# A change to a kernel

A Trainium2 kernel in raw Bass for eight cores. Each change is traced through the code before it is run; then its result is given, and at the end why.

## The inputs

From the reference program:

~~~python
kernel_name = 'mk_rec_standalone_d1_rec_r8_43b0fc'
~~~

The reference program's inputs, by name, type and shape, before any split over the cores:

~~~text
r_dense: float32 [2048, 13]
r_sparse_idx: int32 [2048, 26]
L0_rec_bias: float32 [1, 1]
L0_rec_emb_tables: float32 [26, 12500, 64]
L0_rec_lin_tables: float32 [26, 12500]
L0_rec_Wd: float32 [13, 64]
L0_rec_Wld: float32 [13, 1]
L0_rec_bld: float32 [1]
L0_rec_W1: float32 [1728, 1024]
L0_rec_W2: float32 [1024, 512]
L0_rec_W3: float32 [512, 256]
L0_rec_Wout: float32 [256, 1]
~~~

## The kernel

This version passes the check below.

~~~python
from contextlib import ExitStack
import concourse.bass as bass
from concourse import mybir
F32 = mybir.dt.float32
F32R = mybir.dt.float32r
I32 = mybir.dt.int32
BF16 = mybir.dt.bfloat16
ALU = mybir.AluOpType
ACT = mybir.ActivationFunctionType
AX = mybir.AxisListType
P = 128
CORES = 8
BATCH, FEATURES, VOCAB, DIM, ND = 2048 // CORES, 26, 12500, 64, 13
H1, H2, H3 = 1024, 512, 256
TILES = BATCH // P
ROW = DIM + 1
AUG = ND + 2
FPC = P // DIM
CHUNKS = FEATURES // FPC
PAIR = FPC * ROW
EMB = slice(1, 1 + P)
STEPS = TILES * CHUNKS
BANK = 512
HALVES = H1 // BANK
K2, K3 = H1 // P, H2 // P
PIECE = 2 * P
Q1, Q2 = H1 // PIECE, H2 // PIECE
XRING = 4
STAGES = 4
EARLY = 3
BLOCKS = [(0, 4), (4, 8), (8, 12), (12, 13)]
NB = len(BLOCKS)
PARTS = NB + 1
S_HIDDEN1 = CHUNKS
S_LAYER2 = CHUNKS + 1
S_FM = CHUNKS + 2
S_RELU2 = S_LAYER2 + K2
S_LAYER3 = S_RELU2 + 1
FM_SUM, FM_Y = 2, 4
def deepfm(nc, table, idx, dense_t, dense_w, w1, w2, w3, w_out, out):
    with ExitStack() as ctx:
        def sb(name, shape, dt):
            return ctx.enter_context(nc.sbuf_tensor(name, shape, dt))
        def sem(name):
            return ctx.enter_context(nc.semaphore(name))
        w0_sb = sb("w0_sb", [DIM, H1], F32)
        w1_hi, w1_lo = sb("w1_hi", [P, CHUNKS, H1], F32R), sb("w1_lo", [P, CHUNKS, H1], F32R)
        stage = sb("stage", [P, STAGES, H1], F32)
        w2_sb = sb("w2_sb", [P, K2, H2], F32)
        w3_sb = sb("w3_sb", [P, K3, H3], F32)
        wo = sb("wo", [P, H3], F32)
        raw_idx = sb("raw_idx", [P, TILES, FEATURES], I32)
        feature = sb("feature", [P, TILES, FEATURES], I32)
        table_of = sb("table_of", [P, TILES, FEATURES], F32)
        held_idx = sb("held_idx", [P, TILES, FEATURES], F32)
        rows = sb("rows", [P, TILES, FEATURES], I32)
        emb = sb("emb", [P, TILES, CHUNKS, PAIR], F32)
        ident = sb("ident", [P, P], F32)
        dense = sb("dense", [AUG, BATCH], F32)
        dw = sb("dw", [AUG, P + 1], F32)
        xd = sb("xd", [DIM, BATCH], F32)
        x_hi, x_lo = sb("x_hi", [P, XRING, P], F32R), sb("x_lo", [P, XRING, P], F32R)
        hidden1 = sb("hidden1", [P, TILES, H1], F32)
        hidden2 = sb("hidden2", [P, TILES, H2], F32)
        products = sb("products", [P, H3], F32)
        h1_t = sb("h1_t", [P, TILES, K2, P], F32)
        h2_t = sb("h2_t", [P, TILES, K3, P], F32)
        junk = sb("junk", [P, BANK], BF16)
        part = sb("part", [P, PARTS + 1, PAIR], F32)
        sum_pair = sb("sum_pair", [P, PAIR], F32)
        sum_e = sb("sum_e", [P, DIM], F32)
        linear = sb("linear", [P, TILES], F32)
        sq_parts = sb("sq_parts", [P, TILES, PARTS], F32)
        sq = sb("sq", [P, TILES], F32)
        sum_sq = sb("sum_sq", [P, TILES], F32)
        shallow = sb("shallow", [P, TILES], F32)
        deep = sb("deep", [P, TILES], F32)
        y = sb("y", [P, TILES], F32)
        acc1 = ctx.enter_context(nc.psum_tensor("acc1", [P, TILES, HALVES, BANK], F32))
        late = ctx.enter_context(nc.psum_tensor("late", [P, 2, BANK], F32))
        acc2, acc3 = late[:, 0, :], late[:, 1, :]
        tp = ctx.enter_context(nc.psum_tensor("tp", [P, 2, BANK], F32))
        tpd = tp[:, 1, :]
        s_idx, s_dense, s_wo = sem("idx_landed"), sem("dense_landed"), sem("wo_landed")
        s_w0, s_w2, s_w3 = sem("w0_landed"), sem("w2_landed"), sem("w3_landed")
        s_w1 = [sem(f"w1_landed{c}") for c in range(CHUNKS)]
        s_feature, s_ident, s_zero = sem("feature_numbered"), sem("ident_ready"), sem("part_zeroed")
        s_calc, s_rows = sem("rows_chain"), sem("rows_ready")
        s_chunk = [sem(f"chunk_landed{s}") for s in range(STEPS)]
        s_demb, s_xd, s_dpart = sem("dense_embedded"), sem("xd_ready"), sem("dense_sums_copied")
        s_t, s_xhi, s_xlo, s_xused = sem("transposed"), sem("x_hi_ready"), sem("x_lo_ready"), sem("x_used")
        s_whp, s_whi, s_wlo = sem("w1_hi_in_psum"), sem("w1_hi_ready"), sem("w1_lo_ready")
        s_sq, s_sums, s_fm = sem("squares_done"), sem("block_sums"), sem("fm_chain")
        s_l1, s_r1a, s_r1v = sem("l1_done"), sem("relu1_act"), sem("relu1_dve")
        s_t1, s_h1a, s_h1v = sem("h1_transposed"), sem("h1_copied_act"), sem("h1_copied_dve")
        s_l2, s_r2a, s_r2v = sem("l2_done"), sem("relu2_act"), sem("relu2_dve")
        s_t2, s_h2a, s_h2v = sem("h2_transposed"), sem("h2_copied_act"), sem("h2_copied_dve")
        s_shallow = sem("shallow_chain")
        s_l3, s_deep, s_y, s_out = sem("l3_done"), sem("deep_ready"), sem("y_ready"), sem("out_landed")
        def piece1_t(t, q):
            if t == 0:
                return acc1[:, 0, q // 2, (q % 2) * PIECE:(q % 2 + 1) * PIECE]
            return tp[:, q, 0:PIECE] if q < 2 else acc1[:, 0, q - 2, 0:PIECE]
        def piece2_t(t, r):
            return acc1[:, 0, r, 0:PIECE] if t == 0 else tp[:, r, 0:PIECE]
        def acc2_half(t, r):
            if t == 0:
                return acc2[:, r * PIECE:(r + 1) * PIECE]
            return (acc2 if r == 0 else acc3)[:, 0:PIECE]
        def acc3_of(t):
            return acc3[:, 0:H3] if t == 0 else acc1[:, 1, 0, 0:H3]
        def rounded(c):
            banks = acc1[:, 1, :, :] if c % 2 == 0 else late[:, :, :]
            return banks.rearrange("p h n -> p (h n)")
        def square_count(t, b):
            return TILES + (NB + 1) * t + b + 1
        def step_done(s):
            t, c = divmod(s, CHUNKS)
            if c == CHUNKS - 1:
                return s_l1, HALVES * (t + 1)
            return s_xused, s - t + 1
        block = ctx.enter_context(nc.Block())
        @block.sync
        def _(sp):
            sp.dma_start(raw_idx[:, :, :], idx.rearrange("(p t) f -> p t f", t=TILES)).then_inc(s_idx, 16)
            sp.dma_start(w0_sb[:, :], w1[0:DIM, :]).then_inc(s_w0, 16)
            w1_chunks = w1[DIM:, :].rearrange("(c p) n -> c p n", p=P)
            for c in range(CHUNKS):
                if c >= STAGES:
                    sp.wait_ge(s_whi, c - STAGES + 1)
                    sp.wait_ge(s_wlo, c - STAGES + 1)
                sp.dma_start(stage[:, c % STAGES, :], w1_chunks[c]).then_inc(s_w1[c], 16)
            sp.dma_start(w2_sb[:, :, :], w2.rearrange("(k p) n -> p k n", p=P)).then_inc(s_w2, 16)
            sp.dma_start(w3_sb[:, :, :], w3.rearrange("(k p) n -> p k n", p=P)).then_inc(s_w3, 16)
            sp.dma_start(wo[:, :], w_out.to_broadcast([P, H3])).then_inc(s_wo, 16)
            sp.wait_ge(s_y, TILES)
            sp.dma_start(out.rearrange("(p t) o -> p (t o)", t=TILES), y[:, :]).then_inc(s_out, 16)
            sp.wait_ge(s_out, 16)
        @block.gpsimd
        def _(pool):
            pool.iota(feature[:, :, :], pattern=[[0, TILES], [1, FEATURES]], base=0,
                      channel_multiplier=0).then_inc(s_feature, 1)
            pool.memset(ident[:, :], 0.0).then_inc(s_ident, 1)
            pool.wait_ge(s_ident, 1)
            pool.affine_select(out=ident[:, :], in_=ident[:, :], compare_op=ALU.not_equal, fill=1.0, base=0,
                               pattern=[[-1, P]], channel_multiplier=1).then_inc(s_ident, 1)
            pool.wait_ge(s_rows, 1)
            for s in range(STEPS):
                t, c = divmod(s, CHUNKS)
                for f in range(FPC):
                    row = rows[:, t, FPC * c + f:FPC * c + f + 1]
                    pool.indirect_dma_start(
                        out=emb[:, t, c, f * ROW:(f + 1) * ROW], out_offset=None, in_=table[:, :],
                        in_offset=bass.IndirectOffsetOnAxis(ap=row, axis=0)).then_inc(s_chunk[s], 16)
        @block.scalar
        def _(act):
            act.dma_start(dw[:, :], dense_w).then_inc(s_dense, 16)
            act.dma_start(dense[:, :], dense_t).then_inc(s_dense, 16)
            def square(before, x, total):
                if before > 0:
                    act.wait_ge(s_sq, before)
                shape = junk[:, 0:x.free_size()]
                if len(x.shape) == 3:
                    shape = shape.rearrange("p (c d) -> p c d", d=x.shape[2])
                nc.scalar.activation(shape, x, ACT.Square, accum_out=total).then_inc(s_sq, 1)
            def dense_squares():
                act.wait_ge(s_dpart, 1)
                for t in range(TILES):
                    square(t, part[:, t * PARTS, ROW:ROW + DIM], sq_parts[:, t, NB:NB + 1])
            def x_step(s):
                act.wait_ge(s_t, s + 1)
                if s >= XRING:
                    act.wait_ge(*step_done(s - XRING))
                nc.scalar.activation(x_hi[:, s % XRING, :], tp[:, s % 2, 0:P], ACT.Copy).then_inc(s_xhi, 1)
            def split_weights(c):
                act.wait_ge(s_w1[c], 16)
                if c >= 2:
                    act.wait_ge(s_wlo, c - 1)
                nc.scalar.activation(rounded(c).bitcast(F32R), stage[:, c % STAGES, :], ACT.Copy).then_inc(s_whp, 1)
                nc.scalar.activation(w1_hi[:, c, :], stage[:, c % STAGES, :], ACT.Copy).then_inc(s_whi, 1)
            def block_squares(s):
                t, c = divmod(s, CHUNKS)
                for b, (c0, c1) in enumerate(BLOCKS):
                    if c == c1 - 1:
                        for cc in range(c0, c1):
                            act.wait_ge(s_chunk[t * CHUNKS + cc], 16 * FPC)
                        square(square_count(t, b) - 1, emb[:, t, c0:c1, EMB], sq_parts[:, t, b:b + 1])
            def relu1(t):
                act.wait_ge(s_l1, HALVES * t + 1)
                for q in range(Q1 // 2):
                    nc.scalar.activation(hidden1[:, t, q * PIECE:(q + 1) * PIECE],
                                         acc1[:, t, 0, q * PIECE:(q + 1) * PIECE], ACT.Relu).then_inc(s_r1a, 1)
            def copy1(t):
                for q in range(Q1 // 2):
                    act.wait_ge(s_t1, Q1 * t + (Q1 // 2 if t == 0 else q + 1))
                    nc.scalar.activation(h1_t[:, t, 2 * q:2 * q + 2, :],
                                         piece1_t(t, q).rearrange("p (k n) -> p k n", n=P),
                                         ACT.Copy).then_inc(s_h1a, 1)
            def relu2(t):
                act.wait_ge(s_l2, 1 if t == 0 else 2)
                nc.scalar.activation(hidden2[:, t, 0:PIECE], acc2_half(t, 0), ACT.Relu).then_inc(s_r2a, 1)
            def copy2(t):
                act.wait_ge(s_t2, Q2 * t + 1)
                nc.scalar.activation(h2_t[:, t, 0:2, :], piece2_t(t, 0).rearrange("p (k n) -> p k n", n=P),
                                     ACT.Copy).then_inc(s_h2a, 1)
            def sum_squares(t):
                act.wait_ge(s_fm, FM_SUM * t + 2)
                square(square_count(t, NB) - 1, sum_e[:, :], sum_sq[:, t:t + 1])
            act.wait_ge(s_demb, 1)
            nc.scalar.activation(xd[:, :], tpd[0:DIM, 0:BATCH], ACT.Copy).then_inc(s_xd, 1)
            split_weights(0)
            dense_squares()
            for c in range(1, EARLY):
                split_weights(c)
            for s in range(STEPS):
                x_step(s)
                if s + EARLY < CHUNKS:
                    split_weights(s + EARLY)
                if s == S_HIDDEN1:
                    relu1(0)
                    copy1(0)
                if s == S_RELU2:
                    relu2(0)
                    copy2(0)
                block_squares(s)
                if s == S_FM:
                    sum_squares(0)
            relu1(1)
            copy1(1)
            sum_squares(1)
            relu2(1)
            copy2(1)
        @block.vector
        def _(dve):
            def number_rows():
                nc.vector.scalar_tensor_tensor(table_of[:, :, :], raw_idx[:, :, :], 0.0, feature[:, :, :],
                                               ALU.is_lt, ALU.add).then_inc(s_calc, 1)
                nc.vector.tensor_scalar(held_idx[:, :, :], raw_idx[:, :, :], float(VOCAB - 1), float(-VOCAB), ALU.min,
                                        ALU.max).then_inc(s_calc, 1)
                dve.wait_ge(s_calc, 2)
                nc.vector.scalar_tensor_tensor(rows[:, :, :], table_of[:, :, :], float(VOCAB), held_idx[:, :, :],
                                               ALU.mult, ALU.add).then_inc(s_rows, 1)
            def rest(lo, whole, hi):
                return nc.vector.tensor_tensor(lo, whole, hi, ALU.subtract)
            def split_weights(c):
                dve.wait_ge(s_whp, c + 1)
                rest(w1_lo[:, c, :], stage[:, c % STAGES, :], rounded(c)).then_inc(s_wlo, 1)
            def x_step(s):
                dve.wait_ge(s_xhi, s + 1)
                rest(x_lo[:, s % XRING, :], tp[:, s % 2, 0:P],
                     x_hi[:, s % XRING, :].bitcast(F32)).then_inc(s_xlo, 1)
            def block_sums(s):
                t, c = divmod(s, CHUNKS)
                for b, (c0, c1) in enumerate(BLOCKS):
                    if c == c1 - 1:
                        for cc in range(c0, c1):
                            dve.wait_ge(s_chunk[t * CHUNKS + cc], 16 * FPC)
                        if t > 0:
                            dve.wait_ge(s_fm, FM_SUM * t)
                        nc.vector.tensor_reduce(part[:, 1 + b, :], emb[:, t, c0:c1, :].rearrange("p c d -> p d c"),
                                                AX.X, ALU.add).then_inc(s_sums, 1)
            def relu1(t):
                dve.wait_ge(s_l1, HALVES * t + 2)
                for q in range(Q1 // 2, Q1):
                    at = (q - Q1 // 2) * PIECE
                    nc.vector.tensor_scalar_max(hidden1[:, t, q * PIECE:(q + 1) * PIECE],
                                                acc1[:, t, 1, at:at + PIECE], 0.0).then_inc(s_r1v, 1)
            def copy1(t):
                for q in range(Q1 // 2, Q1):
                    dve.wait_ge(s_t1, Q1 * t + (Q1 if t == 0 else q + 1))
                    nc.vector.tensor_copy(h1_t[:, t, 2 * q:2 * q + 2, :],
                                          piece1_t(t, q).rearrange("p (k n) -> p k n", n=P)).then_inc(s_h1v, 1)
            def relu2(t):
                if t == 0:
                    dve.wait_ge(s_r2a, 1)
                else:
                    dve.wait_ge(s_l2, 3)
                nc.vector.tensor_scalar_max(hidden2[:, t, PIECE:2 * PIECE], acc2_half(t, 1), 0.0).then_inc(s_r2v, 1)
            def copy2(t):
                dve.wait_ge(s_t2, Q2 * t + 2)
                nc.vector.tensor_copy(h2_t[:, t, 2:4, :],
                                      piece2_t(t, 1).rearrange("p (k n) -> p k n", n=P)).then_inc(s_h2v, 1)
            def fm_sums(t):
                dve.wait_ge(s_sums, NB * (t + 1))
                dve.wait_ge(s_zero, 1)
                if t > 0:
                    dve.wait_ge(s_shallow, FM_Y * t)
                nc.vector.tensor_reduce(sum_pair[:, :], part[:, t:t + PARTS, :].rearrange("p n d -> p d n"),
                                        AX.X, ALU.add).then_inc(s_fm, 1)
                dve.wait_ge(s_fm, FM_SUM * t + 1)
                if t > 0:
                    dve.wait_ge(s_sq, square_count(0, NB))
                nc.vector.tensor_tensor(sum_e[:, :], sum_pair[:, 1:1 + DIM], sum_pair[:, ROW:ROW + DIM],
                                        ALU.add).then_inc(s_fm, 1)
            def fm_out(t):
                at = slice(t, t + 1)
                dve.wait_ge(s_sq, square_count(t, NB))
                nc.vector.tensor_reduce(sq[:, at], sq_parts[:, t, :], AX.X, ALU.add).then_inc(s_shallow, 1)
                nc.vector.tensor_tensor(linear[:, at], sum_pair[:, 0:1], sum_pair[:, PAIR - 1:PAIR],
                                        ALU.add).then_inc(s_shallow, 1)
                dve.wait_ge(s_shallow, FM_Y * t + 2)
                nc.vector.tensor_tensor(sq[:, at], sum_sq[:, at], sq[:, at], ALU.subtract).then_inc(s_shallow, 1)
                dve.wait_ge(s_shallow, FM_Y * t + 3)
                nc.vector.scalar_tensor_tensor(shallow[:, at], sq[:, at], 0.5, linear[:, at], ALU.mult,
                                               ALU.add).then_inc(s_shallow, 1)
            def layer4(t):
                dve.wait_ge(s_l3, t + 1)
                if t == 0:
                    dve.wait_ge(s_wo, 16)
                else:
                    dve.wait_ge(s_deep, t)
                nc.vector.scalar_tensor_tensor(products[:, :], acc3_of(t), 0.0, wo[:, :], ALU.max, ALU.mult,
                                               accum_out=deep[:, t:t + 1]).then_inc(s_deep, 1)
                dve.wait_ge(s_deep, t + 1)
                dve.wait_ge(s_shallow, FM_Y * (t + 1))
                nc.vector.tensor_tensor(y[:, t:t + 1], deep[:, t:t + 1], shallow[:, t:t + 1],
                                        ALU.add).then_inc(s_y, 1)
            nc.vector.memset(part[:, 0:PARTS + 1:PARTS, 0:ROW], 0.0).then_inc(s_zero, 1)
            dve.wait_ge(s_feature, 1)
            dve.wait_ge(s_idx, 16)
            number_rows()
            dve.wait_ge(s_xd, 1)
            nc.vector.tensor_copy(
                part[:, 0:PARTS + 1:PARTS, ROW:PAIR],
                tpd[:, BATCH:BATCH + TILES * ROW].rearrange("p (t d) -> p t d", d=ROW)).then_inc(s_dpart, 1)
            for c in range(EARLY):
                split_weights(c)
            for s in range(STEPS):
                x_step(s)
                if s + EARLY < CHUNKS:
                    split_weights(s + EARLY)
                if s == S_HIDDEN1:
                    relu1(0)
                    copy1(0)
                if s == S_RELU2:
                    relu2(0)
                    copy2(0)
                if s == S_LAYER3 + 1:
                    layer4(0)
                block_sums(s)
                if s == S_FM - 1:
                    fm_sums(0)
                if s == S_FM + 1:
                    fm_out(0)
            relu1(1)
            copy1(1)
            fm_sums(1)
            fm_out(1)
            relu2(1)
            copy2(1)
            layer4(1)
        @block.tensor
        def _(pe):
            def embed_dense():
                pe.wait_ge(s_dense, 32)
                nc.tensor.matmul(tpd[0:DIM, 0:BATCH], dw[:, 0:DIM], dense[:, :], start=True, stop=True)
                for t in range(TILES):
                    at = BATCH + t * ROW
                    last = nc.tensor.matmul(tpd[:, at:at + ROW], dense[:, t * P:(t + 1) * P], dw[:, DIM:P + 1],
                                            start=True, stop=True)
                last.then_inc(s_demb, 1)
            def dense_products(t):
                for half in range(HALVES):
                    nc.tensor.matmul(acc1[:, t, half, :], xd[:, t * P:(t + 1) * P],
                                     w0_sb[:, half * BANK:(half + 1) * BANK], start=True, stop=False,
                                     skip_group_check=True)
            def transpose_chunk(s):
                t, c = divmod(s, CHUNKS)
                pe.wait_ge(s_chunk[s], 16 * FPC)
                if s == 1:
                    pe.wait_ge(s_dpart, 1)
                if s >= 2:
                    pe.wait_ge(s_xlo, s - 1)
                nc.tensor.transpose(tp[:, s % 2, 0:P], emb[:, t, c, EMB], ident[:, :]).then_inc(s_t, 1)
            def chunk_product(s, x, w, half, stop=False):
                t, c = divmod(s, CHUNKS)
                return nc.tensor.matmul(acc1[:, t, half, :], x[:, s % XRING, :],
                                        w[:, c, half * BANK:(half + 1) * BANK],
                                        start=False, stop=stop, skip_group_check=True)
            def step(s):
                for half in range(HALVES):
                    chunk_product(s, x_hi, w1_hi, half)
                beside(s)
                transpose_chunk(s + 1)
                if s < CHUNKS:
                    pe.wait_ge(s_wlo, s + 1)
                for half in range(HALVES):
                    chunk_product(s, x_hi, w1_lo, half)
                pe.wait_ge(s_xlo, s + 1)
                for half in range(HALVES):
                    last = chunk_product(s, x_lo, w1_hi, half)
                last.then_inc(s_xused, 1)
            def last_step(s):
                if s < CHUNKS:
                    pe.wait_ge(s_wlo, s + 1)
                for half in range(HALVES):
                    for w in (w1_hi, w1_lo):
                        chunk_product(s, x_hi, w, half)
                    if half == 0:
                        if s + 1 < STEPS:
                            transpose_chunk(s + 1)
                        pe.wait_ge(s_xlo, s + 1)
                    chunk_product(s, x_lo, w1_hi, half, True).then_inc(s_l1, 1)
            def transpose1(t, q):
                if t == 0:
                    pe.wait_ge(s_r1a, Q1 // 2)
                    pe.wait_ge(s_r1v, Q1 // 2)
                elif q < Q1 // 2:
                    pe.wait_ge(s_r1a, Q1 // 2 * t + q + 1)
                else:
                    pe.wait_ge(s_r1v, Q1 // 2 * t + q - Q1 // 2 + 1)
                    pe.wait_ge(s_h2a, 1)
                    pe.wait_ge(s_h2v, 1)
                for k in range(2):
                    at = q * PIECE + k * P
                    last = nc.tensor.transpose(piece1_t(t, q)[:, k * P:(k + 1) * P], hidden1[:, t, at:at + P],
                                               ident[:, :])
                last.then_inc(s_t1, 1)
            def h1_ready(t, k):
                q = k // 2
                if q < Q1 // 2:
                    pe.wait_ge(s_h1a, Q1 // 2 * t + q + 1)
                else:
                    pe.wait_ge(s_h1v, Q1 // 2 * t + q - Q1 // 2 + 1)
            def layer2_first(k):
                h1_ready(0, k)
                if k == 0:
                    pe.wait_ge(s_w2, 16)
                last = nc.tensor.matmul(acc2[:, :], h1_t[:, 0, k, :], w2_sb[:, k, :], start=k == 0, stop=k == K2 - 1)
                if k == K2 - 1:
                    last.then_inc(s_l2, 1)
            def layer2_second(r):
                for k in range(K2):
                    h1_ready(1, k)
                    last = nc.tensor.matmul(acc2_half(1, r), h1_t[:, 1, k, :],
                                            w2_sb[:, k, r * PIECE:(r + 1) * PIECE], start=k == 0, stop=k == K2 - 1)
                last.then_inc(s_l2, 1)
            def transpose2(t, r):
                if r == 0:
                    pe.wait_ge(s_r2a, t + 1)
                else:
                    pe.wait_ge(s_r2v, t + 1)
                for k in range(2):
                    at = r * PIECE + k * P
                    last = nc.tensor.transpose(piece2_t(t, r)[:, k * P:(k + 1) * P], hidden2[:, t, at:at + P],
                                               ident[:, :])
                last.then_inc(s_t2, 1)
            def layer3(t, r):
                if r == 0:
                    pe.wait_ge(s_h2a, t + 1)
                else:
                    pe.wait_ge(s_h2v, t + 1)
                if t == 0 and r == 0:
                    pe.wait_ge(s_w3, 16)
                for k in (2 * r, 2 * r + 1):
                    last = nc.tensor.matmul(acc3_of(t), h2_t[:, t, k, :], w3_sb[:, k, :], start=k == 0,
                                            stop=k == K3 - 1)
                if r == Q2 - 1:
                    last.then_inc(s_l3, 1)
            def beside(s):
                if s == S_HIDDEN1:
                    for q in range(Q1):
                        transpose1(0, q)
                if S_LAYER2 <= s < S_LAYER2 + K2:
                    layer2_first(s - S_LAYER2)
                if s == S_RELU2:
                    for r in range(Q2):
                        transpose2(0, r)
                if s == S_LAYER3:
                    for r in range(Q2):
                        layer3(0, r)
            embed_dense()
            pe.wait_ge(s_w0, 16)
            pe.wait_ge(s_xd, 1)
            dense_products(0)
            pe.wait_ge(s_ident, 2)
            transpose_chunk(0)
            for s in range(STEPS):
                if s == CHUNKS:
                    dense_products(1)
                pe.wait_ge(s_xhi, s + 1)
                if s < CHUNKS:
                    pe.wait_ge(s_whi, s + 1)
                if s % CHUNKS == CHUNKS - 1:
                    last_step(s)
                else:
                    step(s)
            for q in range(Q1):
                transpose1(1, q)
            pe.wait_ge(s_deep, 1)
            layer2_second(0)
            layer2_second(1)
            transpose2(1, 0)
            transpose2(1, 1)
            layer3(1, 0)
            layer3(1, 1)
def kernel(**inputs):
    import numpy as np
    import concourse.bacc as bacc
    from concourse.bass_utils import run_bass_kernel_spmd as run
    a = {k: np.asarray(v) for k, v in inputs.items()}
    emb, lin = a["L0_rec_emb_tables"], a["L0_rec_lin_tables"]
    table = np.empty((FEATURES, VOCAB, ROW), np.float32)
    table[0::2, :, 0], table[0::2, :, 1:] = lin[0::2], emb[0::2]
    table[1::2, :, :DIM], table[1::2, :, DIM] = emb[1::2], lin[1::2]
    table = table.reshape(-1, ROW)
    ones = np.ones((CORES * BATCH, AUG - ND), np.float32)
    x = np.concatenate([a["r_dense"], ones], axis=1).reshape(CORES, P, TILES, AUG)
    dense_t = x.transpose(0, 3, 2, 1).reshape(CORES, AUG, BATCH)
    dense_w = np.zeros((AUG, 2 * DIM + 1), np.float32)
    dense_w[:ND, 0:DIM] = a["L0_rec_Wd"]
    dense_w[:ND, DIM:2 * DIM] = a["L0_rec_Wd"]
    dense_w[:ND, 2 * DIM:] = a["L0_rec_Wld"]
    dense_w[ND, 2 * DIM] = a["L0_rec_bld"][0]
    dense_w[ND + 1, 2 * DIM] = a["L0_rec_bias"][0, 0]
    idx = a["r_sparse_idx"].reshape(CORES, BATCH, FEATURES)
    shared = {"dense_w": dense_w, "w1": a["L0_rec_W1"], "w2": a["L0_rec_W2"], "w3": a["L0_rec_W3"],
              "w_out": a["L0_rec_Wout"].reshape(1, H3)}
    cores = [{k: np.ascontiguousarray(v) for k, v in
              {"table": table, "idx": idx[i], "dense_t": dense_t[i], **shared}.items()} for i in range(CORES)]
    nc = bacc.Bacc("TRN2", target_bir_lowering=False, num_devices=CORES)
    args = [nc.dram_tensor(k, v.shape, mybir.dt.from_np(v.dtype), kind="ExternalInput").ap()
            for k, v in cores[0].items()]
    out = nc.dram_tensor("y_out", (BATCH, 1), F32, kind="ExternalOutput").ap()
    deepfm(nc, *args, out)
    results = run(nc, cores, core_ids=list(range(CORES))).results
    return np.concatenate([r["y_out"] for r in results], axis=0)
~~~

## The check

Each version is built for the chip and then run in the instruction-level simulator with its race detector on. The run must end, and the outputs must be finite and agree with the reference within bounds. A version can fail by a data race, a semaphore race, a deadlock, NaN or inf, wrong values, a read of memory that it has not written, or a refusal by the build. The simulator fills memory that was never written with NaN and refuses most reads of bytes that still belong to an earlier tile.

## Change 1, to the kernel above

~~~diff
--- before.py
+++ after.py
@@ -28,14 +28,18 @@
 XRING = 4
 STAGES = 4
 EARLY = 3
+SLOTS = 14
+UNITS_W2, UNIT_W3, UNITS = CHUNKS, CHUNKS + 4, CHUNKS + 5
 BLOCKS = [(0, 4), (4, 8), (8, 12), (12, 13)]
 NB = len(BLOCKS)
 PARTS = NB + 1
 S_HIDDEN1 = CHUNKS
-S_LAYER2 = CHUNKS + 1
+S_LAYER2 = CHUNKS + 2
 S_FM = CHUNKS + 2
 S_RELU2 = S_LAYER2 + K2
 S_LAYER3 = S_RELU2 + 1
+SPLIT_WITH = {n - EARLY: n for n in range(EARLY, SLOTS)}
+SPLIT_WITH.update({CHUNKS + 1 + n - SLOTS: n for n in range(SLOTS, UNITS)})
 FM_SUM, FM_Y = 2, 4
 def deepfm(nc, table, idx, dense_t, dense_w, w1, w2, w3, w_out, out):
     with ExitStack() as ctx:
@@ -44,10 +48,8 @@
         def sem(name):
             return ctx.enter_context(nc.semaphore(name))
         w0_sb = sb("w0_sb", [DIM, H1], F32)
-        w1_hi, w1_lo = sb("w1_hi", [P, CHUNKS, H1], F32R), sb("w1_lo", [P, CHUNKS, H1], F32R)
+        w_hi, w_lo = sb("w_hi", [P, SLOTS, H1], F32R), sb("w_lo", [P, SLOTS, H1], F32R)
         stage = sb("stage", [P, STAGES, H1], F32)
-        w2_sb = sb("w2_sb", [P, K2, H2], F32)
-        w3_sb = sb("w3_sb", [P, K3, H3], F32)
         wo = sb("wo", [P, H3], F32)
         raw_idx = sb("raw_idx", [P, TILES, FEATURES], I32)
         feature = sb("feature", [P, TILES, FEATURES], I32)
@@ -63,8 +65,8 @@
         hidden1 = sb("hidden1", [P, TILES, H1], F32)
         hidden2 = sb("hidden2", [P, TILES, H2], F32)
         products = sb("products", [P, H3], F32)
-        h1_t = sb("h1_t", [P, TILES, K2, P], F32)
-        h2_t = sb("h2_t", [P, TILES, K3, P], F32)
+        h1_hi, h1_lo = sb("h1_hi", [P, K2, P], F32R), sb("h1_lo", [P, K2, P], F32R)
+        h2_hi, h2_lo = sb("h2_hi", [P, K3, P], F32R), sb("h2_lo", [P, K3, P], F32R)
         junk = sb("junk", [P, BANK], BF16)
         part = sb("part", [P, PARTS + 1, PAIR], F32)
         sum_pair = sb("sum_pair", [P, PAIR], F32)
@@ -82,25 +84,29 @@
         tp = ctx.enter_context(nc.psum_tensor("tp", [P, 2, BANK], F32))
         tpd = tp[:, 1, :]
         s_idx, s_dense, s_wo = sem("idx_landed"), sem("dense_landed"), sem("wo_landed")
-        s_w0, s_w2, s_w3 = sem("w0_landed"), sem("w2_landed"), sem("w3_landed")
-        s_w1 = [sem(f"w1_landed{c}") for c in range(CHUNKS)]
+        s_w0 = sem("w0_landed")
+        s_w = [sem(f"w_landed{n}") for n in range(UNITS)]
         s_feature, s_ident, s_zero = sem("feature_numbered"), sem("ident_ready"), sem("part_zeroed")
         s_calc, s_rows = sem("rows_chain"), sem("rows_ready")
         s_chunk = [sem(f"chunk_landed{s}") for s in range(STEPS)]
         s_demb, s_xd, s_dpart = sem("dense_embedded"), sem("xd_ready"), sem("dense_sums_copied")
         s_t, s_xhi, s_xlo, s_xused = sem("transposed"), sem("x_hi_ready"), sem("x_lo_ready"), sem("x_used")
-        s_whp, s_whi, s_wlo = sem("w1_hi_in_psum"), sem("w1_hi_ready"), sem("w1_lo_ready")
+        s_whp, s_whi, s_wlo = sem("w_hi_in_psum"), sem("w_hi_ready"), sem("w_lo_ready")
         s_sq, s_sums, s_fm = sem("squares_done"), sem("block_sums"), sem("fm_chain")
         s_l1, s_r1a, s_r1v = sem("l1_done"), sem("relu1_act"), sem("relu1_dve")
-        s_t1, s_h1a, s_h1v = sem("h1_transposed"), sem("h1_copied_act"), sem("h1_copied_dve")
+        s_t1, s_h1hi, s_h1lo = sem("h1_transposed"), sem("h1_hi_ready"), sem("h1_lo_ready")
         s_l2, s_r2a, s_r2v = sem("l2_done"), sem("relu2_act"), sem("relu2_dve")
-        s_t2, s_h2a, s_h2v = sem("h2_transposed"), sem("h2_copied_act"), sem("h2_copied_dve")
+        s_t2, s_h2hi, s_h2lo = sem("h2_transposed"), sem("h2_hi_ready"), sem("h2_lo_ready")
         s_shallow = sem("shallow_chain")
         s_l3, s_deep, s_y, s_out = sem("l3_done"), sem("deep_ready"), sem("y_ready"), sem("out_landed")
         def piece1_t(t, q):
             if t == 0:
                 return acc1[:, 0, q // 2, (q % 2) * PIECE:(q % 2 + 1) * PIECE]
             return tp[:, q, 0:PIECE] if q < 2 else acc1[:, 0, q - 2, 0:PIECE]
+        def copies1(t):
+            return [(0, 2), (2, 2)] if t == 0 else [(q, 1) for q in range(Q1)]
+        def pieces1_t(t, q):
+            return acc1[:, 0, q // 2, :] if t == 0 else piece1_t(t, q)
         def piece2_t(t, r):
             return acc1[:, 0, r, 0:PIECE] if t == 0 else tp[:, r, 0:PIECE]
         def acc2_half(t, r):
@@ -109,9 +115,20 @@
             return (acc2 if r == 0 else acc3)[:, 0:PIECE]
         def acc3_of(t):
             return acc3[:, 0:H3] if t == 0 else acc1[:, 1, 0, 0:H3]
-        def rounded(c):
-            banks = acc1[:, 1, :, :] if c % 2 == 0 else late[:, :, :]
-            return banks.rearrange("p h n -> p (h n)")
+        def landed(n):
+            return stage[:, n % STAGES, :]
+        def rounded(n):
+            if n >= SLOTS:
+                return [(slice(h * BANK, (h + 1) * BANK), acc3[:, :]) for h in range(HALVES)]
+            banks = acc1[:, 1, :, :] if n % 2 == 0 else late[:, :, :]
+            return [(slice(0, H1), banks.rearrange("p h n -> p (h n)"))]
+        def parts_before(n):
+            return n if n <= SLOTS else SLOTS + HALVES * (n - SLOTS)
+        def w2_at(w, k, a, b):
+            at = k % 2 * H2
+            return w[:, (UNITS_W2 + k // 2) % SLOTS, at + a:at + b]
+        def w3_at(w, k):
+            return w[:, UNIT_W3 % SLOTS, k * H3:(k + 1) * H3]
         def square_count(t, b):
             return TILES + (NB + 1) * t + b + 1
         def step_done(s):
@@ -125,14 +142,21 @@
             sp.dma_start(raw_idx[:, :, :], idx.rearrange("(p t) f -> p t f", t=TILES)).then_inc(s_idx, 16)
             sp.dma_start(w0_sb[:, :], w1[0:DIM, :]).then_inc(s_w0, 16)
             w1_chunks = w1[DIM:, :].rearrange("(c p) n -> c p n", p=P)
-            for c in range(CHUNKS):
-                if c >= STAGES:
-                    sp.wait_ge(s_whi, c - STAGES + 1)
-                    sp.wait_ge(s_wlo, c - STAGES + 1)
-                sp.dma_start(stage[:, c % STAGES, :], w1_chunks[c]).then_inc(s_w1[c], 16)
-            sp.dma_start(w2_sb[:, :, :], w2.rearrange("(k p) n -> p k n", p=P)).then_inc(s_w2, 16)
-            sp.dma_start(w3_sb[:, :, :], w3.rearrange("(k p) n -> p k n", p=P)).then_inc(s_w3, 16)
-            sp.dma_start(wo[:, :], w_out.to_broadcast([P, H3])).then_inc(s_wo, 16)
+            w2_units = w2.rearrange("(u k p) n -> u p k n", p=P, k=2)
+            for n in range(UNITS):
+                if n >= STAGES:
+                    sp.wait_ge(s_whp, parts_before(n - STAGES + 1))
+                    sp.wait_ge(s_wlo, parts_before(n - STAGES + 1))
+                if n < CHUNKS:
+                    sp.dma_start(landed(n), w1_chunks[n]).then_inc(s_w[n], 16)
+                elif n < UNIT_W3:
+                    sp.dma_start(landed(n).rearrange("p (k n) -> p k n", n=H2),
+                                 w2_units[n - UNITS_W2]).then_inc(s_w[n], 16)
+                else:
+                    sp.dma_start(landed(n).rearrange("p (k n) -> p k n", n=H3),
+                                 w3.rearrange("(k p) n -> p k n", p=P)).then_inc(s_w[n], 16)
+                if n == UNITS_W2:
+                    sp.dma_start(wo[:, :], w_out.to_broadcast([P, H3])).then_inc(s_wo, 16)
             sp.wait_ge(s_y, TILES)
             sp.dma_start(out.rearrange("(p t) o -> p (t o)", t=TILES), y[:, :]).then_inc(s_out, 16)
             sp.wait_ge(s_out, 16)
@@ -172,12 +196,19 @@
                 if s >= XRING:
                     act.wait_ge(*step_done(s - XRING))
                 nc.scalar.activation(x_hi[:, s % XRING, :], tp[:, s % 2, 0:P], ACT.Copy).then_inc(s_xhi, 1)
-            def split_weights(c):
-                act.wait_ge(s_w1[c], 16)
-                if c >= 2:
-                    act.wait_ge(s_wlo, c - 1)
-                nc.scalar.activation(rounded(c).bitcast(F32R), stage[:, c % STAGES, :], ACT.Copy).then_inc(s_whp, 1)
-                nc.scalar.activation(w1_hi[:, c, :], stage[:, c % STAGES, :], ACT.Copy).then_inc(s_whi, 1)
+            def split_weights(n):
+                act.wait_ge(s_w[n], 16)
+                if n >= SLOTS:
+                    act.wait_ge(*step_done(CHUNKS + n - SLOTS))
+                for i, (at, bank) in enumerate(rounded(n)):
+                    if n == SLOTS and i == 0:
+                        act.wait_ge(s_wlo, SLOTS)
+                    elif n >= SLOTS:
+                        act.wait_ge(s_wlo, parts_before(n) + i)
+                    elif n >= 2:
+                        act.wait_ge(s_wlo, n - 1)
+                    nc.scalar.activation(w_hi[:, n % SLOTS, at], landed(n)[:, at], ACT.Copy).then_inc(s_whi, 1)
+                    nc.scalar.activation(bank.bitcast(F32R), landed(n)[:, at], ACT.Copy).then_inc(s_whp, 1)
             def block_squares(s):
                 t, c = divmod(s, CHUNKS)
                 for b, (c0, c1) in enumerate(BLOCKS):
@@ -191,18 +222,24 @@
                     nc.scalar.activation(hidden1[:, t, q * PIECE:(q + 1) * PIECE],
                                          acc1[:, t, 0, q * PIECE:(q + 1) * PIECE], ACT.Relu).then_inc(s_r1a, 1)
             def copy1(t):
-                for q in range(Q1 // 2):
-                    act.wait_ge(s_t1, Q1 * t + (Q1 // 2 if t == 0 else q + 1))
-                    nc.scalar.activation(h1_t[:, t, 2 * q:2 * q + 2, :],
-                                         piece1_t(t, q).rearrange("p (k n) -> p k n", n=P),
-                                         ACT.Copy).then_inc(s_h1a, 1)
+                if t > 0:
+                    act.wait_ge(s_l2, t)
+                for q, n in copies1(t):
+                    act.wait_ge(s_t1, Q1 * t + q + n)
+                    nc.scalar.activation(h1_hi[:, 2 * q:2 * (q + n), :],
+                                         pieces1_t(t, q).rearrange("p (k n) -> p k n", n=P),
+                                         ACT.Copy).then_inc(s_h1hi, n)
             def relu2(t):
                 act.wait_ge(s_l2, 1 if t == 0 else 2)
                 nc.scalar.activation(hidden2[:, t, 0:PIECE], acc2_half(t, 0), ACT.Relu).then_inc(s_r2a, 1)
             def copy2(t):
-                act.wait_ge(s_t2, Q2 * t + 1)
-                nc.scalar.activation(h2_t[:, t, 0:2, :], piece2_t(t, 0).rearrange("p (k n) -> p k n", n=P),
-                                     ACT.Copy).then_inc(s_h2a, 1)
+                if t > 0:
+                    act.wait_ge(s_l3, t)
+                for r in range(Q2):
+                    act.wait_ge(s_t2, Q2 * t + r + 1)
+                    nc.scalar.activation(h2_hi[:, 2 * r:2 * r + 2, :],
+                                         piece2_t(t, r).rearrange("p (k n) -> p k n", n=P),
+                                         ACT.Copy).then_inc(s_h2hi, 1)
             def sum_squares(t):
                 act.wait_ge(s_fm, FM_SUM * t + 2)
                 square(square_count(t, NB) - 1, sum_e[:, :], sum_sq[:, t:t + 1])
@@ -214,8 +251,8 @@
                 split_weights(c)
             for s in range(STEPS):
                 x_step(s)
-                if s + EARLY < CHUNKS:
-                    split_weights(s + EARLY)
+                if s in SPLIT_WITH:
+                    split_weights(SPLIT_WITH[s])
                 if s == S_HIDDEN1:
                     relu1(0)
                     copy1(0)
@@ -242,9 +279,10 @@
                                                ALU.mult, ALU.add).then_inc(s_rows, 1)
             def rest(lo, whole, hi):
                 return nc.vector.tensor_tensor(lo, whole, hi, ALU.subtract)
-            def split_weights(c):
-                dve.wait_ge(s_whp, c + 1)
-                rest(w1_lo[:, c, :], stage[:, c % STAGES, :], rounded(c)).then_inc(s_wlo, 1)
+            def split_weights(n):
+                for i, (at, bank) in enumerate(rounded(n)):
+                    dve.wait_ge(s_whp, parts_before(n) + i + 1)
+                    rest(w_lo[:, n % SLOTS, at], landed(n)[:, at], bank).then_inc(s_wlo, 1)
             def x_step(s):
                 dve.wait_ge(s_xhi, s + 1)
                 rest(x_lo[:, s % XRING, :], tp[:, s % 2, 0:P],
@@ -266,10 +304,11 @@
                     nc.vector.tensor_scalar_max(hidden1[:, t, q * PIECE:(q + 1) * PIECE],
                                                 acc1[:, t, 1, at:at + PIECE], 0.0).then_inc(s_r1v, 1)
             def copy1(t):
-                for q in range(Q1 // 2, Q1):
-                    dve.wait_ge(s_t1, Q1 * t + (Q1 if t == 0 else q + 1))
-                    nc.vector.tensor_copy(h1_t[:, t, 2 * q:2 * q + 2, :],
-                                          piece1_t(t, q).rearrange("p (k n) -> p k n", n=P)).then_inc(s_h1v, 1)
+                for q, n in copies1(t):
+                    dve.wait_ge(s_h1hi, Q1 * t + q + n)
+                    these = slice(2 * q, 2 * (q + n))
+                    rest(h1_lo[:, these, :], pieces1_t(t, q).rearrange("p (k n) -> p k n", n=P),
+                         h1_hi[:, these, :].bitcast(F32)).then_inc(s_h1lo, n)
             def relu2(t):
                 if t == 0:
                     dve.wait_ge(s_r2a, 1)
@@ -277,9 +316,11 @@
                     dve.wait_ge(s_l2, 3)
                 nc.vector.tensor_scalar_max(hidden2[:, t, PIECE:2 * PIECE], acc2_half(t, 1), 0.0).then_inc(s_r2v, 1)
             def copy2(t):
-                dve.wait_ge(s_t2, Q2 * t + 2)
-                nc.vector.tensor_copy(h2_t[:, t, 2:4, :],
-                                      piece2_t(t, 1).rearrange("p (k n) -> p k n", n=P)).then_inc(s_h2v, 1)
+                for r in range(Q2):
+                    dve.wait_ge(s_h2hi, Q2 * t + r + 1)
+                    pair = slice(2 * r, 2 * r + 2)
+                    rest(h2_lo[:, pair, :], piece2_t(t, r).rearrange("p (k n) -> p k n", n=P),
+                         h2_hi[:, pair, :].bitcast(F32)).then_inc(s_h2lo, 1)
             def fm_sums(t):
                 dve.wait_ge(s_sums, NB * (t + 1))
                 dve.wait_ge(s_zero, 1)
@@ -327,8 +368,8 @@
                 split_weights(c)
             for s in range(STEPS):
                 x_step(s)
-                if s + EARLY < CHUNKS:
-                    split_weights(s + EARLY)
+                if s in SPLIT_WITH:
+                    split_weights(SPLIT_WITH[s])
                 if s == S_HIDDEN1:
                     relu1(0)
                     copy1(0)
@@ -379,28 +420,28 @@
                                         start=False, stop=stop, skip_group_check=True)
             def step(s):
                 for half in range(HALVES):
-                    chunk_product(s, x_hi, w1_hi, half)
+                    chunk_product(s, x_hi, w_hi, half)
                 beside(s)
                 transpose_chunk(s + 1)
                 if s < CHUNKS:
                     pe.wait_ge(s_wlo, s + 1)
                 for half in range(HALVES):
-                    chunk_product(s, x_hi, w1_lo, half)
+                    chunk_product(s, x_hi, w_lo, half)
                 pe.wait_ge(s_xlo, s + 1)
                 for half in range(HALVES):
-                    last = chunk_product(s, x_lo, w1_hi, half)
+                    last = chunk_product(s, x_lo, w_hi, half)
                 last.then_inc(s_xused, 1)
             def last_step(s):
                 if s < CHUNKS:
                     pe.wait_ge(s_wlo, s + 1)
                 for half in range(HALVES):
-                    for w in (w1_hi, w1_lo):
+                    for w in (w_hi, w_lo):
                         chunk_product(s, x_hi, w, half)
                     if half == 0:
                         if s + 1 < STEPS:
                             transpose_chunk(s + 1)
                         pe.wait_ge(s_xlo, s + 1)
-                    chunk_product(s, x_lo, w1_hi, half, True).then_inc(s_l1, 1)
+                    chunk_product(s, x_lo, w_hi, half, True).then_inc(s_l1, 1)
             def transpose1(t, q):
                 if t == 0:
                     pe.wait_ge(s_r1a, Q1 // 2)
@@ -409,32 +450,29 @@
                     pe.wait_ge(s_r1a, Q1 // 2 * t + q + 1)
                 else:
                     pe.wait_ge(s_r1v, Q1 // 2 * t + q - Q1 // 2 + 1)
-                    pe.wait_ge(s_h2a, 1)
-                    pe.wait_ge(s_h2v, 1)
+                    pe.wait_ge(s_h2lo, Q2)
                 for k in range(2):
                     at = q * PIECE + k * P
                     last = nc.tensor.transpose(piece1_t(t, q)[:, k * P:(k + 1) * P], hidden1[:, t, at:at + P],
                                                ident[:, :])
                 last.then_inc(s_t1, 1)
-            def h1_ready(t, k):
-                q = k // 2
-                if q < Q1 // 2:
-                    pe.wait_ge(s_h1a, Q1 // 2 * t + q + 1)
-                else:
-                    pe.wait_ge(s_h1v, Q1 // 2 * t + q - Q1 // 2 + 1)
-            def layer2_first(k):
-                h1_ready(0, k)
-                if k == 0:
-                    pe.wait_ge(s_w2, 16)
-                last = nc.tensor.matmul(acc2[:, :], h1_t[:, 0, k, :], w2_sb[:, k, :], start=k == 0, stop=k == K2 - 1)
+            def three_products(acc, hi, lo, w, k, first, last):
+                nc.tensor.matmul(acc, hi[:, k, :], w(w_hi, k), start=first, stop=False)
+                nc.tensor.matmul(acc, hi[:, k, :], w(w_lo, k), start=False, stop=False)
+                return nc.tensor.matmul(acc, lo[:, k, :], w(w_hi, k), start=False, stop=last)
+            def layer2(t, acc, cols, k):
+                if t == 0:
+                    pe.wait_ge(s_whi, parts_before(UNITS_W2 + k // 2 + 1))
+                    pe.wait_ge(s_wlo, parts_before(UNITS_W2 + k // 2 + 1))
+                pe.wait_ge(s_h1lo, Q1 * t + k // 2 + 1)
+                last = three_products(acc, h1_hi, h1_lo, lambda w, k: w2_at(w, k, *cols), k, k == 0, k == K2 - 1)
                 if k == K2 - 1:
                     last.then_inc(s_l2, 1)
+            def layer2_first(k):
+                layer2(0, acc2[:, :], (0, H2), k)
             def layer2_second(r):
                 for k in range(K2):
-                    h1_ready(1, k)
-                    last = nc.tensor.matmul(acc2_half(1, r), h1_t[:, 1, k, :],
-                                            w2_sb[:, k, r * PIECE:(r + 1) * PIECE], start=k == 0, stop=k == K2 - 1)
-                last.then_inc(s_l2, 1)
+                    layer2(1, acc2_half(1, r), (r * PIECE, (r + 1) * PIECE), k)
             def transpose2(t, r):
                 if r == 0:
                     pe.wait_ge(s_r2a, t + 1)
@@ -446,15 +484,12 @@
                                                ident[:, :])
                 last.then_inc(s_t2, 1)
             def layer3(t, r):
-                if r == 0:
-                    pe.wait_ge(s_h2a, t + 1)
-                else:
-                    pe.wait_ge(s_h2v, t + 1)
                 if t == 0 and r == 0:
-                    pe.wait_ge(s_w3, 16)
+                    pe.wait_ge(s_whi, parts_before(UNITS))
+                    pe.wait_ge(s_wlo, parts_before(UNITS))
+                pe.wait_ge(s_h2lo, Q2 * t + r + 1)
                 for k in (2 * r, 2 * r + 1):
-                    last = nc.tensor.matmul(acc3_of(t), h2_t[:, t, k, :], w3_sb[:, k, :], start=k == 0,
-                                            stop=k == K3 - 1)
+                    last = three_products(acc3_of(t), h2_hi, h2_lo, w3_at, k, k == 0, k == K3 - 1)
                 if r == Q2 - 1:
                     last.then_inc(s_l3, 1)
             def beside(s):
~~~

### Trace

**Step 1. Hunks in order.**
- Constants: `SLOTS = 14`, units W2 13..16, W3 17, `UNITS = 18`. `S_LAYER2` moves 14→15, so `S_RELU2 = 23` and `S_LAYER3 = 24`. `SPLIT_WITH` is {0:3 … 10:13, 14:14, 15:15, 16:16, 17:17}.
- Buffers: `w_hi`/`w_lo` with 14 slots replace `w1_*`, `w2_sb` and `w3_sb`; `h1_hi/lo` and `h2_hi/lo` are shared by both tiles and replace `h1_t` and `h2_t`.
- Semaphores: `s_w[18]`, `s_h1hi/lo`, `s_h2hi/lo`.
- Helpers: `copies1`, `pieces1_t`, `landed`, a `rounded` that yields parts, `parts_before`, `w2_at`, `w3_at`.
- SP: one loop loads 18 units through the 4 stage slots; `wo` follows unit 13.
- ACT and DVE: `split_weights` goes by part; `copy1`/`copy2` write hi on ACT and lo on DVE.
- PE: three products per k in layers 2 and 3.

**Step 2. Space.** `w_hi` and `w_lo` grow by 2×4096 B; `w2_sb` (16384) and `w3_sb` (4096) go; the h1 and h2 pairs keep 8192 and 4096. The net is 12288 B less per partition. The PSUM tensors are unchanged at 8 banks.

**Step 3. Does the part counting agree?** `parts_before`: 13→13, 14→14, 15→16, 16→18, 17→20, 18→22. ACT increments `s_whi` and `s_whp` once per part: 14 single parts, then 4×2, giving 22. DVE does the same with `s_wlo`. For unit 14 DVE waits `s_whp` at 15 and 16. PE's `s_whi >= s + 1` concerns s<13 only, where part and unit numbers match. The counts agree.

**Step 4. Can SP overwrite a stage slot still being read?** At n=4 SP waits whp≥1 and wlo≥1; at n=17 (slot 1, previously unit 13) 14 and 14. ACT now writes `w_hi` first and the bank second, and `s_whp` sits on the second. The Trainium skill's PSUM page states that the ScalarE queue is strict FIFO, so whp covers the earlier read of the slot. DVE's read is covered by wlo.

**Step 5. Does a later unit overwrite W1 data that tile 1 still needs?** Units 14..17 take slots 0..3, last read by steps 13..16. `act.wait_ge(*step_done(CHUNKS + n - SLOTS))`: n=14 gives step 13, `(s_xused, 13)`. Steps 0..11 raise it to 12, step 12 uses `s_l1`, step 13 makes 13. n=17 gives step 16, value 16, also right. The increment sits on the step's last matmul, after the `w_lo` products. DVE's write of `w_lo` follows `s_whp`, which follows that wait. Unit 13 takes slot 13, which no chunk uses.

**Step 6. Do the scratch banks collide?** Unit 12 uses `acc1[:, 1]`; before `dense_products(1)`, `last_step(12)` waits `s_wlo` 13. Unit 13 uses both `late` banks after `s_wlo >= 12`, when unit 11 is finished. Unit 14 part 0 writes `acc3` after wlo≥14, part 1 after 15; unit 15 after 16 and 17. Each ACT write thus follows the DVE read before it. From step 15 PE writes `acc2`, which is `late` bank 0, while ACT and DVE use bank 1: different banks. `acc2` was last read by DVE for unit 13, and `layer2` waits wlo≥14. `layer3(0)` writes `acc3` only after wlo≥22.

**Step 7. Can the late splits deadlock?** ACT at s=14: `x_step(14)`, then xused≥13. PE step 13 needs `relu1(0)` on both engines, which stand at s=13, and xlo≥14 from DVE `x_step(13)`. It finishes without unit 14. DVE at s=14 runs `x_step(14)` before waiting on whp. For unit 15, PE step 14 needs xlo≥15, already made. For unit 16, PE step 15 runs `layer2_first(0)`, needing wlo≥14 and h1lo≥1, then xlo≥16; all precede the split in DVE order. For unit 17, step 16 again needs only wlo 14. k=2 at step 17 needs unit 14; k=4 at 19 needs unit 15; k=6 at 21 needs unit 16. None waits ahead of its split.

The FM chain: `sum_squares(0)` on ACT at s=15 needs `fm_sums(0)` on DVE at s=14. `fm_out(0)` at s=16 needs squares count 7, which is 2 dense, 4 blocks and the sum. It closes.

**Step 8. Later stages with the moved numbers.** Layer 2 for k=0..7 runs in steps 15..22. ACT at s=23 waits l2≥1 and runs `relu2(0)`; PE's `beside(23)` transposes; ACT and DVE copy. `layer3(0)` is in step 24, still an ordinary `step`. DVE runs `layer4(0)` at s=25 after `x_step(25)`, so `last_step(25)` is not held.

**Step 9. Are shared h1 and h2 buffers reused too early?** `copy1(1)` on ACT waits `s_l2 >= 1`, after all tile 0 products; DVE's lo write follows `s_h1hi` 5..8. PE's second layer waits h1lo≥5..8. `copy2(1)` waits `s_l3 >= 1`; `layer3(1)` waits h2lo 3 and 4. Tile 0's DVE reads of the hi buffers precede the h1lo/h2lo values that PE waited for.

Transposed banks: `copies1(0)` reads bank 0 after s_t1≥2, when PE has moved to bank 1; DVE reads bank 0 after h1hi≥2 while ACT may read bank 1. `transpose1(1, q>=2)` waits h2lo≥2 before writing `acc1[:, 0]`, so both reads of `piece2_t(0, r)` are over. `transpose2(1, r)` into `tp` follows h1lo 8.

**Step 10. Are operands and indices legal?** `w2_at` maps k=0,1 to slot 13, 2..7 to 0,1,2, column k%2·512; the load `(u k p) n -> u p k n` places the same k there. `w3_at` uses slot 3, k·256. Each DVE subtraction in `rest` has one PSUM input. The hi and lo tensors are written as F32R, and both matmul operands are F32R. The shapes [128,4,128] for the bank copies and [128,2,128] for the single pieces match.

**Step 11. Do accumulation flags hold?** `three_products` starts only at k=0, hi·hi, and stops at the last lo·hi. Other matmuls between steps go to `acc1` and `tp`, so no `first_mm` falls in the `acc2` bank. The dropped lo·lo term is a second-order rounding, as in layer 1.

**Step 12. What of `.then_inc(s_h1hi, n)` with n=2?** The Trainium skill's overview says compute semaphores increment by 1, whereas tile 0's copies add 2 on ACT and DVE. The wait thresholds 2, 4, 5..8 fit the sums. It remains unsettled whether the builder takes a compute increment of 2, since no line prints its rule.

**Step 13. Weighing.** No ordering or value fault was found. The riskiest new access is ACT overwriting `w_hi` slots 0..3 under tile 1, closed by `act.wait_ge(*step_done(CHUNKS + n - SLOTS))`. The remaining doubt is the increment of 2, which would be a refusal by the build. The forecast is a pass.

Verdict before the run: it passes the check (chance of passing: 84 in 100).

### Result

The version passed the check. It also gave the right result on a Trainium2 chip.

## Why change 1 passed

A near version failed with a data race:

~~~text
PsumBankConflict: PSUM bank conflict (core 0): Activation READ(acc1) and the earlier PE WRITE(acc1) both use PSUM bank 0, partitions 0-31, and nothing orders them: the earlier instruction is PE instruction #105 and engine Activation is only synchronized with PE instructions through #103.
Prior Instruction I-934 :  PE Matmult out=[dt.float32@acc1_set+384:[[2048, 128], [1, 128]]] in=[dt.float32@ident_set:[[128, 128], [1, 128]], dt.float32@hidden1_set+384:[[2048, 128], [1, 128]]] start_tensor_calc=True stop_tensor_calc=True is_transpose=True tile_size=(128, 128) tile_position=(0, 0)  update:S[h1_transposed]++1
[cut]
~~~

From that version to this one:

~~~diff
--- before.py
+++ after.py
@@ -104,4 +104,8 @@
                 return acc1[:, 0, q // 2, (q % 2) * PIECE:(q % 2 + 1) * PIECE]
             return tp[:, q, 0:PIECE] if q < 2 else acc1[:, 0, q - 2, 0:PIECE]
+        def copies1(t):
+            return [(0, 2), (2, 2)] if t == 0 else [(q, 1) for q in range(Q1)]
+        def pieces1_t(t, q):
+            return acc1[:, 0, q // 2, :] if t == 0 else piece1_t(t, q)
         def piece2_t(t, r):
             return acc1[:, 0, r, 0:PIECE] if t == 0 else tp[:, r, 0:PIECE]
@@ -221,9 +225,9 @@
                 if t > 0:
                     act.wait_ge(s_l2, t)
-                for q in range(Q1):
-                    act.wait_ge(s_t1, Q1 * t + q + 1)
-                    nc.scalar.activation(h1_hi[:, 2 * q:2 * q + 2, :],
-                                         piece1_t(t, q).rearrange("p (k n) -> p k n", n=P),
-                                         ACT.Copy).then_inc(s_h1hi, 1)
+                for q, n in copies1(t):
+                    act.wait_ge(s_t1, Q1 * t + q + n)
+                    nc.scalar.activation(h1_hi[:, 2 * q:2 * (q + n), :],
+                                         pieces1_t(t, q).rearrange("p (k n) -> p k n", n=P),
+                                         ACT.Copy).then_inc(s_h1hi, n)
             def relu2(t):
                 act.wait_ge(s_l2, 1 if t == 0 else 2)
@@ -301,9 +305,9 @@
                                                 acc1[:, t, 1, at:at + PIECE], 0.0).then_inc(s_r1v, 1)
             def copy1(t):
-                for q in range(Q1):
-                    dve.wait_ge(s_h1hi, Q1 * t + q + 1)
-                    pair = slice(2 * q, 2 * q + 2)
-                    rest(h1_lo[:, pair, :], piece1_t(t, q).rearrange("p (k n) -> p k n", n=P),
-                         h1_hi[:, pair, :].bitcast(F32)).then_inc(s_h1lo, 1)
+                for q, n in copies1(t):
+                    dve.wait_ge(s_h1hi, Q1 * t + q + n)
+                    these = slice(2 * q, 2 * (q + n))
+                    rest(h1_lo[:, these, :], pieces1_t(t, q).rearrange("p (k n) -> p k n", n=P),
+                         h1_hi[:, these, :].bitcast(F32)).then_inc(s_h1lo, n)
             def relu2(t):
                 if t == 0:
~~~

Splitting each tile 0 transposed piece into hi and lo makes ACT and DVE both read each `acc1[:, 0]` bank, and the near version let ACT begin while PE was still filling the bank. For tile 0, `piece1_t` puts pieces 0 and 1 in one bank and pieces 2 and 3 in the next.

The near version's ACT loop waited `s_t1` at `Q1 * t + q + 1`, so at 1 for piece 0. PE, whose waits in `transpose1(0, 1)` are on `relu1` counts already reached and not on ACT's read, went on to write piece 1 into columns 256 to 511 of the same bank. The message names exactly this: an ACT read against `acc1_set+384`, the second transpose of piece 1 (#105), with ACT synchronized only through #103. The columns are disjoint. The rule, from the message and the Trainium skill's PSUM page, goes by bank and quadrant, not by address.

Here `copies1(0)` is `[(0, 2), (2, 2)]`. `act.wait_ge(s_t1, Q1 * t + q + n)` therefore waits for 2 and then 4, and one ACT instruction reads a whole finished bank. DVE waits for `s_h1hi` at 2 and 4, so its read of a bank follows ACT's read and, through it, PE's writes. Tile 1 keeps one piece per step because its four pieces lie in four banks. The starting kernel was protected by waits of `Q1 // 2` on ACT and `Q1` on DVE.

The trace in hindsight. The forecast was right. Step 9 decided it: "`copies1(0)` reads bank 0 after s_t1≥2, when PE has moved to bank 1" is the line that separates this version from the racing one. Step 13 instead ranked the overwriting of `w_hi` slots 0..3 as the riskiest access; `step_done` does order that one.

The recounted values hold: 22 parts, 12288 B less, `s_xused` 13 to 16, and splits of units 14 to 17 at s=14 to 17.

The result settles the doubt of step 12: the build takes a compute increment of 2, and the waits at 2 and 4 are met.

To carry over. When a copy out of PSUM is moved or split into pieces, check for each wait whether the producing engine may still be writing another piece of the same bank; disjoint columns do not separate them.
